# A change to a kernel

A Trainium2 kernel in raw Bass. Each change is traced through the code before it is run; then its result is given, and at the end why.

## The inputs

From the reference program:

~~~python
kernel_name = 'mk_adj_preln_d4_adj_r2_91ec05'
~~~

The reference program's inputs, by name, type and shape:

~~~text
x: float32 [4096, 128]
adj: float32 [4096, 4096]
L0_gnn_W: float32 [128, 128]
L0_gnn_b: float32 [128]
L1_gnn_weight: float32 [128, 128]
L1_gnn_bias: float32 [128]
L2_gnn_W: float32 [128, 128]
L2_gnn_b: float32 [128]
L3_gnn_weights: float32 [128, 128]
~~~

## The kernel

This version passes the check below. Parts that the changes do not touch are left out, as marked.

~~~python
import concourse.bass as bass
from concourse import mybir
from contextlib import ExitStack
FP32 = mybir.dt.float32
FP32R = mybir.dt.float32r
ALU = mybir.AluOpType
ACT = mybir.ActivationFunctionType
N = 4096
F = 128
P = 128
LAYERS = 4
SLAB = 512
SLABS = N // SLAB
TILES = SLAB // P
CHUNKS = N // SLAB
UNIT = 2 * SLAB
LAST = CHUNKS - 1
RING = 7
SPLIT = 4
RING_PER_SLAB = 2 * LAST
UNITS_PER_SLAB = 2 * CHUNKS
LN_EPS = 1e-5
TINY = 1e-15
TINY2 = TINY * TINY
MAXNORM = 1.0 - 1e-5
CLIP = 1.0 - 1e-7
ATANH_MAX = 6.1030338227611125
SERIES_BELOW = 0.25
SERIES = [1.0 / 11, 1.0 / 9, 1.0 / 7, 1.0 / 5, 1.0 / 3]
STEPS_AT = {0: ["stats"], 2: ["sum"], 3: ["ln", "turn_deg"], 4: ["deg1"], 6: ["scale", "own", "own"], 7: ["h"],
            8: ["turn_h", "rows"], 9: ["hT", "evac"], 10: ["times_w"], 11: ["s_next"]}
def first_pass(i):
    below = [(i, c, h) for c in range(i - 1) for h in range(2)] if i < SLABS else []
    late = [(i, i - 1, h) for h in range(2)] if 0 < i < SLABS else []
    above = [(i, c, h) for c in range(i + 1, LAST) for h in range(2)]
    steps, pos, own, turn = [], 0, 0, 0
    while pos <= 11 or below or late or above:
        for name in STEPS_AT.get(pos, []):
            if name in ("stats", "ln", "h", "turn_h", "hT", "times_w", "s_next") and i >= SLABS - 1:
                continue
            if name in ("sum", "turn_deg", "deg1", "scale", "own", "evac") and i == 0:
                continue
            if name == "rows" and i == SLABS:
                continue
            unit = None
            if name == "own":
                unit, own = (i - 1, i - 1, own), own + 1
            steps.append((name, unit))
        mine = late if pos >= 6 and late else below
        if mine and (turn == 0 or not above):
            steps.append(("below", mine.pop(0)))
        elif above:
            steps.append(("above", above.pop(0)))
        elif mine:
            steps.append(("below", mine.pop(0)))
        turn = 1 - turn
        pos += 1
    return steps
FIRST_PASS = [first_pass(i) for i in range(SLABS + 1)]
def ring_order():
    units = [u for steps in FIRST_PASS for name, u in steps if name in ("below", "above")]
    for i in range(SLABS - 3, -1, -1):
        units += [(i, c, h) for c in range(LAST - 1, i, -1) for h in range(2)]
    return units
def split_order():
    units = [u for steps in FIRST_PASS for name, u in steps if name in ("below", "own")]
    for i in range(SLABS - 2, -1, -1):
        units += [(i, c, h) for c in range(LAST, i, -1) for h in range(2)]
    return units
RING0 = ring_order()
SPLIT0 = split_order()
PASS1_RING = 2 * (6 * (SLABS - 1) + LAST)
PASS1_SPLIT = 2 * (SLABS * (SLABS - 1) // 2 + SLABS)
EVACS0 = 2 * SLABS - 1
ABOVE = [u for u in RING0[:PASS1_RING] if u[1] > u[0]]
AT = dict(turn_o=1, x=4, ln=6, h=8, turn_h=7, hT=10, times_w=9, s_next=12)
AT_HYP = dict(turn_o=1, relu=4, post1=5, post2=7, tanh=8, x=9, ln=11, h=12, turn_h=11, hT=14, times_w=13, s_next=15)
AT_HYP0 = dict(turn_o=1, relu=4, post1=4, post2=5, tanh=6, x=6, ln=7, h=8, turn_h=7, hT=9, times_w=9, s_next=11)
GROUPS = [(6, 2), (4, 2), (2, 2), (1, 1), (0, 1)]
PASS2 = len(SPLIT0) - PASS1_SPLIT
POST0 = dict(turn_o=0, x=3, ln=5, h=6, turn_h=5, hT=7, times_w=6, s_next=8)
POST0_LAST = dict(turn_o=1, x=4, ln=5, h=6, turn_h=5, hT=7, times_w=6, s_next=8)
HYP_PAIR = [9, 12, 14, 15, 17, 19]
HYP_ONE = [13, 15, 16, 17, 18, 19]
HYP_LAST = [8, 9, 10, 11, 12, 13]
def schedule():
    at = {}
    for n in range(SLABS):
        base, steps = (7 * n, POST0) if n < SLABS - 1 else (PASS2, POST0_LAST)
        for name, off in steps.items():
            at.setdefault(base + off, []).append((name, n))
    for q, (slab, width) in enumerate(GROUPS):
        n = LAST - slab
        base, offs = (7 * n, HYP_PAIR if width == 2 else HYP_ONE) if slab else (PASS2, HYP_LAST)
        for k, off in enumerate(offs):
            at.setdefault(base + off, []).append((f"hyp{k + 1}", q))
    return at
SCHEDULE = schedule()
def split_index(layer, slab, u):
    return layer * SLABS * UNITS_PER_SLAB + slab * UNITS_PER_SLAB + u
def ring_laps(layer, slab):
    return len(RING0) // RING + (layer - 1) * SLABS * RING_PER_SLAB // RING + slab * (RING_PER_SLAB // RING)
def evac_index(layer, slab):
    return EVACS0 + (layer - 1) * SLABS + slab
def slab0_chunks(layer):
    return list(range(LAST, -1, -1)) if layer == 1 else list(range(CHUNKS))
def place(layer, slab):
    return LAST - slab if layer == 1 else slab
def build(nc, adj, adj_rows, x_in, w_in, bias_in, out):
    ctx = ExitStack()
    with ctx:
        def sb(name, shape, dt=FP32):
            return ctx.enter_context(nc.sbuf_tensor(name, shape, dt))
        def pb(name, shape):
            return ctx.enter_context(nc.psum_tensor(name, shape, FP32))
        def sem(name):
            return ctx.enter_context(nc.semaphore(name))
        raw = sb("raw", [P, RING, UNIT])
        res = sb("res", [P, SLABS, 2 * UNIT])
        diag = sb("diag", [P, 2 * UNIT])
        hi = sb("hi", [P, SPLIT, UNIT], FP32R)
        lo = sb("lo", [P, SPLIT, UNIT], FP32R)
        x = sb("x", [P, N // P, F])
        s_next = sb("s_next", [P, N // P, F])
        s_hi = sb("s_hi", [P, N // P, F], FP32R)
        s_lo = sb("s_lo", [P, N // P, F], FP32R)
        w = sb("w", [P, LAYERS, F])
        bias = sb("bias", [P, 3, F])
        hyp_b = sb("hyp_b", [P, 1, F])
        o_sb = sb("o_sb", [P, SLAB])
        h = sb("h", [P, TILES, F])
        hT = sb("hT", [P, SLAB])
        above = sb("above", [P, 2, TILES, CHUNKS])
        above_sum = sb("above_sum", [P, TILES])
        row_part = o_sb
        ident = sb("ident", [P, P])
        ident_r = sb("ident_r", [P, P], FP32R)
        ones = sb("ones", [P, P])
        mean_r = sb("mean_r", [P, P], FP32R)
        scale_d = sb("scale_d", [P, N // P])
        deg1 = sb("deg1", [P, TILES])
        minus_half = sb("minus_half", [P, TILES])
        half = sb("half", [P, 2, 2 * TILES])
        stats = sb("stats", [P, TILES, 6])
        mv = sb("mv", [P, TILES, 2])
        var_eps = sb("var_eps", [P, TILES])
        rstd = sb("rstd", [P, TILES])
        ln_scale = sb("ln_scale", [P, TILES])
        ln_bias = sb("ln_bias", [P, TILES])
        spare = sb("spare", [P, 1])
        junk_a = sb("junk_a", [P, 2 * TILES, F])
        junk_v = sb("junk_v", [P, 2 * TILES, F])
        sq = sb("sq", [P, 2, 2 * TILES])
        nrm = sb("nrm", [P, 2, 2 * TILES])
        hyp = sb("hyp", [P, 32, 2 * TILES])
        bstat = sb("bstat", [P, 16])
        acc = [pb(f"acc{b}", [P, SLAB]) for b in range(2)]
        row_ps = [pb(f"row_ps{b}", [P, SLAB]) for b in range(2)]
        deg_ps = pb("deg_ps", [P, TILES])
        o_ps = pb("o_ps", [P, TILES, P])
        h_ps = pb("h_ps", [P, SLAB])
        m_ps = pb("m_ps", [P, TILES, F])
        raw_landed = [sem(f"raw_landed{n}") for n in range(RING)]
        res_landed = sem("res_landed")
        diag_landed = sem("diag_landed")
        consts_landed = sem("consts_landed")
        out_landed = sem("out_landed")
        pool_consts = sem("pool_consts")
        act_consts = sem("act_consts")
        dve_consts = sem("dve_consts")
        hi_ready = sem("hi_ready")
        lo_ready = sem("lo_ready")
        unit_used = sem("unit_used")
        s_hi_ready = sem("s_hi_ready")
        s_lo_ready = sem("s_lo_ready")
        acc_free = sem("acc_free")
        row_step = sem("row_step")
        above_ready = sem("above_ready")
        above_summed = sem("above_summed")
        rows_summed = sem("rows_summed")
        deg_ready = sem("deg_ready")
        deg1_ready = sem("deg1_ready")
        d_ready = sem("d_ready")
        o_turned = sem("o_turned")
        relu_ready = sem("relu_ready")
# ... lines 186 to 188 left out
        stats_ready = sem("stats_ready")
        mv_ready = sem("mv_ready")
        var_ready = sem("var_ready")
        rstd_ready = sem("rstd_ready")
        scale_ready = sem("scale_ready")
        ln_ready = sem("ln_ready")
        h_ready = sem("h_ready")
        h_turned = sem("h_turned")
        hT_ready = sem("hT_ready")
        m_ready = sem("m_ready")
        hyp_sq = sem("hyp_sq")
        hyp_step = sem("hyp_step")
        hyp_to_pool = sem("hyp_to_pool")
        hyp_pow = sem("hyp_pow")
        hyp_to_act = sem("hyp_to_act")
        hyp_act = sem("hyp_act")
        m_copied = sem("m_copied")
        hyp_done = sem("hyp_done")
        bias_step = sem("bias_step")
        bias_pow = sem("bias_pow")
        bias_tanh = sem("bias_tanh")
        HYP_TO_ACT = 3 * len(GROUPS)
        HYP_TO_POOL = 2 * len(GROUPS)
        LINKS = {0: 1, 1: 6, 2: 1, 3: 0}
        def rows(t, slab, k=None):
            return t[:, bass.ds(slab * TILES, TILES), :] if k is None else t[:, bass.ds(slab * TILES + k, 1), :]
        def d_of(slab, k=None):
            return scale_d[:, bass.ds(slab * TILES, TILES)] if k is None else scale_d[:, bass.ds(slab * TILES + k, 1)]
        def source0(unit):
            i, c, hh = unit
            if c == LAST:
                return res[:, i, hh * UNIT:(hh + 1) * UNIT], res_landed, 16 * (i + 1)
            if c == i:
                return diag[:, hh * UNIT:(hh + 1) * UNIT], diag_landed, 16 * (i + 1)
            n = RING0.index(unit) if c < i else len(RING0) - 1 - RING0[::-1].index(unit)
            return raw[:, n % RING, :], raw_landed[n % RING], 16 * (n // RING + 1)
        def source(layer, slab, u, chunks):
            c, hh = chunks[u // 2], u % 2
            if c == LAST:
                return res[:, bass.ds(slab, 1), hh * UNIT:(hh + 1) * UNIT], None, None
            r = u - (2 if LAST in chunks[:u // 2] else 0)
            return raw[:, r % RING:r % RING + 1, :], raw_landed[r % RING], (ring_laps(layer, slab) + r // RING + 1) * 16
        def slabs_of(eng, layer, body):
            body(layer, 0, slab0_chunks(layer))
            with eng.Fori(0, (SLABS - 2) // 2) as it:
                body(layer, it * 2 + 1, list(range(CHUNKS)), 1)
                body(layer, it * 2 + 2, list(range(CHUNKS)), 0)
            body(layer, SLABS - 1, list(range(CHUNKS)))
        def table(layer, slab):
            first = isinstance(slab, int) and slab == 0
            if layer == (2 if first else 1):
                return AT_HYP0 if first else AT_HYP
            return AT
        block = ctx.enter_context(nc.Block())
        @block.sync
        def _(sp):
            def load_unit(slot, row, user, used, landed, adj=adj):
                if user is not None:
                    sp.wait_ge(user, used)
                sp.dma_start(raw[:, slot, :], adj[bass.ds(row, P), :]).then_inc(landed, 16)
            def row_of(i, c, hh):
                return ((i * CHUNKS + c) * 2 + hh) * P
            def user_of(n):
                if n < PASS1_RING and RING0[n] in ABOVE:
                    return above_ready, ABOVE.index(RING0[n]) + 1
                return lo_ready, SPLIT0.index(RING0[n]) + 1
            def load0(n):
                user, used = user_of(n - RING) if n >= RING else (None, None)
                above = n < PASS1_RING and RING0[n] in ABOVE
                load_unit(n % RING, row_of(*RING0[n]), user, used, raw_landed[n % RING], adj_rows if above else adj)
            sp.dma_start(x[:], x_in).then_inc(consts_landed, 16)
            sp.dma_start(w[:], w_in).then_inc(consts_landed, 16)
            sp.dma_start(bias[:], bias_in).then_inc(consts_landed, 16)
            for i in range(SLABS):
                ns = [n for n in range(PASS1_RING) if RING0[n][0] == i]
                for k, n in enumerate(ns):
                    if k == RING:
                        both = adj[row_of(i, LAST, 0):row_of(i, LAST, 0) + 2 * P, :].rearrange("(h p) n -> p h n", p=P)
                        sp.dma_start(res[:, i, :].rearrange("p (h n) -> p h n", h=2), both).then_inc(res_landed, 16)
                    load0(n)
                if i < LAST:
                    if i >= 1:
                        sp.wait_ge(lo_ready, SPLIT0.index((i - 1, i - 1, 1)) + 1)
                    both = adj[row_of(i, i, 0):row_of(i, i, 0) + 2 * P, :].rearrange("(h p) n -> p h n", p=P)
                    sp.dma_start(diag[:].rearrange("p (h n) -> p h n", h=2), both).then_inc(diag_landed, 16)
            for n in range(PASS1_RING, len(RING0)):
                load0(n)
            def body(layer, slab, chunks, parity=None):
                skip = 2 if layer == 1 else 0
                first = isinstance(slab, int) and slab == 0
                for r, (c, hh) in enumerate((c, hh) for c in chunks if c != LAST for hh in range(2)):
                    if r >= RING:
                        u = r - RING + (skip if first else 0)
                        user, used = lo_ready, split_index(layer, slab, u) + 1
                    elif first and layer == 1:
                        user, used = user_of(len(RING0) - RING + r)
                    else:
                        user, used = lo_ready, split_index(layer, slab, r + RING + skip) - UNITS_PER_SLAB + 1
                    load_unit(r % RING, slab * (CHUNKS * 2 * P) + (c * 2 + hh) * P, user, used, raw_landed[r % RING])
            for layer in range(1, LAYERS):
                slabs_of(sp, layer, body)
        @block.scalar
        def _(act):
            def split_hi(src, landed, value, g, slot):
                if landed is not None:
                    act.wait_ge(landed, value)
                if not isinstance(g, int) or g >= SPLIT:
                    act.wait_ge(unit_used, g - SPLIT + 1)
                nc.scalar.copy(hi[:, slot:slot + 1, :] if len(src.shape) == 3 else hi[:, slot, :], src).then_inc(hi_ready, 1)
            def free_acc(units, bank, dst):
                act.wait_ge(unit_used, units)
                nc.scalar.copy(dst, acc[bank][:]).then_inc(acc_free, 1)
            def squares(src, kind, at):
                for k in range(TILES):
                    last = nc.scalar.activation(junk_a[:, kind * TILES + k, :], src[:, k:k + 1, :], ACT.Square,
                                                accum_out=sq[:, kind, at + k:at + k + 1])
                return last
            def h_step(p, slab):
                act.wait_ge(ln_ready, p + 1)
                if not isinstance(p, int) or p >= 1:
                    act.wait_ge(h_turned, p)
                for k in range(TILES):
                    last = nc.scalar.activation(h[:, k:k + 1, :], rows(x, slab, k), ACT.Relu,
                                                bias=ln_bias[:, k:k + 1], scale=ln_scale[:, k:k + 1])
                last.then_inc(h_ready, 1)
            def hT_step(p):
                act.wait_ge(h_turned, p + 1)
                if not isinstance(p, int) or p >= 1:
                    act.wait_ge(m_ready, p)
                nc.scalar.copy(hT[:], h_ps[:]).then_inc(hT_ready, 1)
            def s_next_step(p, slab, seen):
                act.wait_ge(m_ready, p + 1)
                if seen is not None:
                    act.wait_ge(s_lo_ready, seen)
                nc.scalar.copy(rows(s_next, slab), m_ps[:]).then_inc(m_copied, 1)
            def split_s(layer, slab):
                m = layer * SLABS + place(layer, slab)
                if layer == 1:
                    act.wait_ge(hyp_done, place(layer, slab) + 1)
                else:
                    act.wait_ge(m_copied, m + 1)
                nc.scalar.copy(rows(s_hi, slab), rows(s_next, slab)).then_inc(s_hi_ready, 1)
            def after(n, slab, at, table, layer):
                p = n + SLABS
# ... lines 333 to 344 left out
                if at == table["h"]:
                    h_step(p, slab)
                if at == table["hT"]:
                    hT_step(p)
                if at == table["s_next"]:
                    s_next_step(p, slab, layer * SLABS)
            def scheduled(t):
                for name, n in SCHEDULE.get(t, []):
# ... lines 353 to 356 left out
                    else:
                        q = n
                        w4 = GROUPS[q][1] * TILES
                        V = lambda i: hyp[:, i, 0:w4]
                    if name == "h":
# ... lines 362 to 365 left out
                        squares(h, 0, half_at).then_inc(hyp_sq, 1)
                    if name == "hT":
                        hT_step(p)
                    if name == "s_next":
                        s_next_step(p, slab, SLABS)
                        act.wait_ge(m_copied, p + 1)
                        squares(rows(s_next, slab), 1, half_at).then_inc(hyp_sq, 1)
                    if name == "hyp2":
                        act.wait_ge(hyp_to_act, 3 * q + 1)
                        nc.scalar.activation(V(1), V(0), ACT.Ln, bias=1.0)
                        nc.scalar.activation(V(2), V(0), ACT.Ln, bias=1.0, scale=-1.0).then_inc(hyp_act, 1)
                    if name == "hyp3":
                        act.wait_ge(hyp_to_act, 3 * q + 2)
# ... lines 379 to 383 left out
                    if name == "hyp6":
                        act.wait_ge(hyp_to_act, 3 * q + 3)
                        for k in range(w4):
                            sk = rows(s_next, GROUPS[q][0], k)
                            last = nc.scalar.activation(sk, sk, ACT.Copy, scale=hyp[:, 24, k:k + 1])
                        last.then_inc(hyp_act, 1)
            act.wait_ge(pool_consts, 2)
            nc.scalar.copy(ident_r[:], ident[:])
            nc.scalar.mul(mean_r[:], ones[:], 1.0 / P).then_inc(act_consts, 1)
            act.wait_ge(consts_landed, 48)
            nc.scalar.activation(junk_a[:, 0, :], bias[:, 1, :], ACT.Square, accum_out=bstat[:, 0:1]).then_inc(bias_step, 1)
            act.wait_ge(bias_step, 3)
            nc.scalar.activation(bstat[:, 4:5], bstat[:, 3:4], ACT.Tanh).then_inc(bias_tanh, 1)
            def split0(g):
                src, landed, value = source0(SPLIT0[g])
                split_hi(src, landed, value, g, g % SPLIT)
            h_step(0, 0)
            hT_step(0)
            s_next_step(0, 0, None)
            for i in range(SLABS + 1):
                for name, unit in FIRST_PASS[i]:
                    if name in ("below", "own"):
                        split0(SPLIT0.index(unit))
                    if name == "above":
# ... lines 408 to 435 left out
            def body(layer, slab, chunks, parity=None):
                first = isinstance(slab, int) and slab == 0
                if isinstance(slab, int):
                    parity = slab % 2
                n = layer * SLABS + slab - 1
                prev, lay = (LAST, layer) if first else (slab - 1, layer + 1)
                for u in range(UNITS_PER_SLAB):
                    if first and u % 2 == 0:
                        split_s(layer, chunks[u // 2])
                    src, landed, value = source(layer, slab, u, chunks)
                    split_hi(src, landed, value, split_index(layer, slab, u), u % SPLIT)
                    if first and layer == 1:
                        scheduled(PASS2 + u)
                        continue
                    if u == 3:
                        act.wait_ge(o_turned, n)
                        free_acc(split_index(layer, slab, 0), parity, o_sb[:])
                    if lay < LAYERS:
                        after(n, prev, u, table(layer, slab), lay)
                    elif u == AT["h"]:
                        send(n, prev)
            def send(n, slab):
                act.wait_ge(x_ready, n + 1)
                act.dma_start(out[:, bass.ds(slab * TILES, TILES), :], rows(x, slab)).then_inc(out_landed, 16)
            for layer in range(1, LAYERS):
                slabs_of(act, layer, body)
# ... lines 462 to 467 left out
        def _(dve):
            steps = {}
            def link(s, ins, base=0):
                steps[s.name] = steps.get(s.name, 0) + 1
                ins.then_inc(s, 1)
                dve.wait_ge(s, base + steps[s.name])
            def split_lo(src, g, slot):
                dve.wait_ge(hi_ready, g + 1)
                flat = len(src.shape) == 2
                hs = hi[:, slot, :] if flat else hi[:, slot:slot + 1, :]
                ls = lo[:, slot, :] if flat else lo[:, slot:slot + 1, :]
                last = nc.vector.tensor_tensor(ls, src, hs.bitcast(FP32), ALU.subtract)
                last.then_inc(lo_ready, 1)
                return last
            def x_step(n, slab, layer):
# ... lines 483 to 517 left out
            def carry_wait():
                nc.vector.memset(spare[:], 0.0)
            def post1_step(n):
                dve.wait_ge(relu_ready, 2 * (n - SLABS) + 2)
                nc.vector.tensor_scalar(sq[:, :, 0:TILES], sq[:, :, 0:TILES], TINY2, None,
                                        ALU.max).then_inc(hyp_to_pool, 1)
# ... lines 524 to 536 left out
            def stats_step(p, slab, xr):
# ... lines 538 to 548 left out
                dve.wait_ge(mv_ready, p + 1)
                nc.vector.tensor_scalar(var_eps[:], mv[:, :, 1], LN_EPS, None, ALU.add).then_inc(var_ready, 1)
            def ln_step(p, slab, layer):
                dve.wait_ge(rstd_ready, p + 1)
                if not isinstance(p, int) or p >= 1:
                    dve.wait_ge(h_ready, p)
                if layer == 2:
                    nc.vector.tensor_tensor(ln_scale[:], rstd[:], d_of(slab), ALU.mult).then_inc(scale_ready, 1)
                else:
                    nc.vector.tensor_copy(ln_scale[:], rstd[:]).then_inc(scale_ready, 1)
                dve.wait_ge(scale_ready, p + 1)
                nc.vector.scalar_tensor_tensor(ln_bias[:], mv[:, :, 0], -1.0, ln_scale[:], ALU.mult,
                                               ALU.mult).then_inc(ln_ready, 1)
            done = {"steps": 0, "seen": 0}
            def do(ins):
                ins.then_inc(hyp_step, 1)
                done["steps"] += 1
                return done["steps"]
            def needs(step):
                if step > done["seen"]:
                    dve.wait_ge(hyp_step, step)
                    done["seen"] = step
            def tt(o, a, b, op, need=0):
                needs(need)
                return do(nc.vector.tensor_tensor(o, a, b, op))
            def ts(o, a, s1, op0, need=0, s2=None, op1=None):
                needs(need)
                return do(nc.vector.tensor_scalar(o, a, s1, s2, op0, *([] if op1 is None else [op1])))
            def stt(o, a, s, b, op0, op1, need=0):
                needs(need)
                return do(nc.vector.scalar_tensor_tensor(o, a, s, b, op0, op1))
            def hyper(q, step):
                slab, width = GROUPS[q]
                w4 = width * TILES
                V = lambda i: hyp[:, i, 0:w4]
# ... lines 584 to 610 left out
                if step == 4:
# ... lines 612 to 615 left out
                    a = tt(V(12), V(11), V(11), ALU.mult)
                    b = ts(V(14), V(13), 2.0, ALU.mult, b, 1.0, ALU.add)
                    a = tt(V(15), V(12), V(5), ALU.mult, need=a)
                    b = stt(V(19), V(14), y2, V(11), ALU.add, ALU.mult, need=b)
                    c = stt(V(13), V(15), y2, V(14), ALU.mult, ALU.add, need=a)
                    a = ts(V(12), V(15), -1.0, ALU.mult, a, 1.0, ALU.add)
                    c = ts(V(22), V(13), TINY, ALU.max, need=c)
                    needs(c)
# ... lines 624 to 629 left out
                    a = tt(V(22), V(14), V(14), ALU.mult)
                    b = stt(V(27), V(13), 2.0, V(19), ALU.mult, ALU.add, need=b)
                    a = tt(V(28), V(22), V(5), ALU.mult, need=a)
                    b = tt(V(29), V(27), V(15), ALU.mult, need=b)
                    a = tt(V(30), V(29), V(28), ALU.add, need=b)
                    needs(a)
                    nc.vector.tensor_scalar(V(17), V(30), TINY2, None, ALU.max).then_inc(hyp_to_pool, 1)
                    dve.wait_ge(hyp_to_pool, 2 * q + 2)
                    a = ts(V(12), V(17), SERIES[0], ALU.mult)
                    for coef in SERIES[1:]:
                        a = stt(V(12), V(12), coef, V(17), ALU.add, ALU.mult, need=a)
                    ts(V(11), V(12), 1.0, ALU.add, need=a)
                if step == 5:
                    needs(done["steps"])
                    dve.wait_ge(hyp_pow, 2 * q + 2)
                    c = do(nc.vector.reciprocal(V(19), V(18)))
                    dve.wait_ge(hyp_act, 4 * q + 3)
                    a = stt(V(22), V(21), -0.5, V(20), ALU.mult, ALU.add)
                    a = stt(V(23), V(22), ATANH_MAX, V(19), ALU.min, ALU.mult, need=a)
                    b = tt(V(12), V(11), V(23), ALU.subtract, need=a)
                    b = stt(V(13), V(18), SERIES_BELOW, V(12), ALU.is_lt, ALU.mult, need=b)
                    b = tt(V(22), V(13), V(23), ALU.add, need=b)
                    tt(V(25), V(22), V(15), ALU.mult, need=b)
                    nc.vector.tensor_tensor(V(24), V(22), V(14), ALU.mult).then_inc(hyp_to_act, 1)
                if step == 6:
                    needs(done["steps"])
                    dve.wait_ge(hyp_act, 4 * q + 4)
                    for k in range(w4):
                        sk = rows(s_next, slab, k)
                        last = nc.vector.scalar_tensor_tensor(sk, hyp_b[:], hyp[:, 25, k:k + 1], sk, ALU.mult, ALU.add)
                        if k % TILES == TILES - 1:
                            last.then_inc(hyp_done, 1)
            def scheduled(t):
                for name, n in SCHEDULE.get(t, []):
                    if name == "x":
                        x_step(n, LAST - n, 1)
                        stats_step(n + SLABS, LAST - n, n + 1)
                    if name == "ln":
                        ln_step(n + SLABS, LAST - n, 1)
                    if name[:3] == "hyp":
                        hyper(n, int(name[3]))
            def after(n, slab, at, table, layer):
                p = n + SLABS
                if at == table.get("post1"):
                    post1_step(n)
                if at == table.get("post2"):
                    post2_step(n)
                if at == table["x"]:
                    x_step(n, slab, layer)
                    if layer < LAYERS:
                        stats_step(p, slab, n + 1)
                if layer < LAYERS and at == table["ln"]:
                    ln_step(p, slab, layer)
            def split_s(layer, slab):
                m = layer * SLABS + place(layer, slab)
                dve.wait_ge(s_hi_ready, m + 1)
                nc.vector.tensor_tensor(rows(s_lo, slab), rows(s_next, slab), rows(s_hi, slab).bitcast(FP32),
                                        ALU.subtract).then_inc(s_lo_ready, 1)
            nc.vector.memset(half[:], 0.5)
            nc.vector.memset(minus_half[:], -0.5).then_inc(dve_consts, 1)
            dve.wait_ge(bias_step, 1)
            nc.vector.tensor_scalar(bstat[:, 1:2], bstat[:, 0:1], TINY2, None, ALU.max).then_inc(bias_step, 1)
            dve.wait_ge(bias_pow, 1)
            nc.vector.tensor_scalar(bstat[:, 3:4], bstat[:, 2:3], 1.0, None, ALU.mult).then_inc(bias_step, 1)
            dve.wait_ge(bias_step, 3)
            nc.vector.reciprocal(bstat[:, 5:6], bstat[:, 3:4]).then_inc(bias_step, 1)
            dve.wait_ge(bias_tanh, 1)
            nc.vector.tensor_scalar(bstat[:, 6:7], bstat[:, 4:5], MAXNORM, None, ALU.min).then_inc(bias_step, 1)
            dve.wait_ge(bias_step, 5)
            nc.vector.tensor_tensor(bstat[:, 7:8], bstat[:, 6:7], bstat[:, 5:6], ALU.mult).then_inc(bias_step, 1)
            dve.wait_ge(bias_step, 6)
            nc.vector.tensor_scalar(hyp_b[:, 0, :], bias[:, 1, :], bstat[:, 7:8], None, ALU.mult).then_inc(bias_step, 1)
            dve.wait_ge(bias_step, 7)
            nc.vector.scalar_tensor_tensor(junk_v[:, 0, :], hyp_b[:, 0, :], 1.0, hyp_b[:, 0, :], ALU.mult, ALU.mult,
                                           accum_out=bstat[:, 8:9]).then_inc(bias_step, 1)
            dve.wait_ge(bias_step, 8)
            nc.vector.tensor_scalar(bstat[:, 9:10], bstat[:, 8:9], -1.0, 1.0, ALU.mult, ALU.add).then_inc(bias_step, 1)
            dve.wait_ge(bias_step, 9)
            dve.wait_ge(consts_landed, 48)
            stats_step(0, 0, None)
            ln_step(0, 0, 0)
            def add_rows(src, landed, value, fresh=False, final=False):
                dve.wait_ge(landed, value)
                a, b = src[:, 0:SLAB], src[:, SLAB:UNIT]
                if fresh:
                    link(row_step, nc.vector.tensor_tensor(row_part[:], a, b, ALU.add))
                    return
                link(row_step, nc.vector.tensor_tensor(row_part[:], row_part[:], a, ALU.add))
                last = nc.vector.tensor_tensor(row_part[:], row_part[:], b, ALU.add)
                if final:
                    last.then_inc(rows_summed, 1)
                else:
                    link(row_step, last)
            def split0(g):
                src, _, _ = source0(SPLIT0[g])
                split_lo(src, g, g % SPLIT)
            for i in range(SLABS + 1):
                for name, unit in FIRST_PASS[i]:
                    if name in ("below", "own"):
                        split0(SPLIT0.index(unit))
                    if name == "stats":
                        stats_step(i + 1, i + 1, None)
                    if name == "ln":
                        ln_step(i + 1, i + 1, 0)
                    if name == "scale":
                        dve.wait_ge(s_hi_ready, i)
                        for k in range(TILES):
                            last = nc.vector.scalar_tensor_tensor(
                                rows(s_lo, i - 1, k), rows(s_next, i - 1, k), d_of(i - 1, k),
                                rows(s_hi, i - 1, k).bitcast(FP32), ALU.mult, ALU.subtract)
                        last.then_inc(s_lo_ready, 1)
                    if name == "rows":
                        for hh in range(2):
                            add_rows(res[:, i, hh * UNIT:(hh + 1) * UNIT], res_landed, 16 * (i + 1), fresh=hh == 0)
                    if name == "sum":
                        k = i - 1
                        if k >= 1:
                            below = [SPLIT0.index(u) for n, u in FIRST_PASS[k] if n == "below"]
                            dve.wait_ge(unit_used, max(below) + 1)
                            last = nc.vector.tensor_tensor(row_part[:], row_part[:], row_ps[k % 2][:], ALU.add)
                            if k == LAST:
                                last.then_inc(rows_summed, 1)
                            else:
                                link(row_step, last)
                        if k < LAST:
                            for hh in range(2):
                                add_rows(diag[:, hh * UNIT:(hh + 1) * UNIT], diag_landed, 16 * (k + 1), final=hh == 1)
                        if k < LAST - 1:
                            dve.wait_ge(above_ready, sum(2 * (LAST - 1 - j) for j in range(k + 1)))
                            nc.vector.tensor_reduce(above_sum[:], above[:, k % 2, :, k + 1:LAST], mybir.AxisListType.X,
                                                    ALU.add).then_inc(above_summed, 1)
                    if name == "deg1":
                        dve.wait_ge(deg_ready, i)
                        if i - 1 < LAST - 1:
                            dve.wait_ge(above_summed, i)
                            nc.vector.scalar_tensor_tensor(deg1[:], deg_ps[:], 1.0, above_sum[:], ALU.add,
                                                           ALU.add).then_inc(deg1_ready, 1)
                        else:
                            nc.vector.tensor_scalar(deg1[:], deg_ps[:], 1.0, None, ALU.add).then_inc(deg1_ready, 1)
            def second_unit(gg):
                split0(gg)
                for e in range(SLABS, EVACS0 - 1):
                    slab = SLABS - 2 - (e - SLABS)
                    end = PASS1_SPLIT + (LAST - slab) * (SLABS - slab)
                    if gg == end + SPLIT - 2:
                        join(e, slab, end)
            def join(e, slab, units):
                dve.wait_ge(unit_used, units)
                part = rows(s_next, slab).rearrange("p t f -> p (t f)")
                nc.vector.tensor_tensor(part, part, acc[e % 2][:], ALU.add).then_inc(acc_free, 1)
            dve.wait_ge(acc_free, SLABS)
            for u in range(PASS2):
                second_unit(PASS1_SPLIT + u)
                scheduled(u)
            def body(layer, slab, chunks, parity=None):
                n = layer * SLABS + slab - 1
                first = isinstance(slab, int) and slab == 0
                prev, lay = (LAST, layer) if first else (slab - 1, layer + 1)
                for u in range(UNITS_PER_SLAB):
                    if first and u % 2 == 0:
                        split_s(layer, chunks[u // 2])
                    src, _, value = source(layer, slab, u, chunks)
                    split_lo(src, split_index(layer, slab, u), u % SPLIT)
                    if first and layer == 1:
                        if u == 2:
                            join(EVACS0 - 1, 0, len(SPLIT0))
                        scheduled(PASS2 + u)
                    else:
                        after(n, prev, u, table(layer, slab), lay)
# ... lines 799 to 802 left out
        def _(pe):
            def contract(bank, c, hh, slot, first, last_unit, g, rows_to=None, rowsum=None):
                pe.wait_ge(lo_ready, g + 1)
                for t in range(2):
                    j = c * TILES + hh * 2 + t
                    a, b = hi[:, slot, t * SLAB:(t + 1) * SLAB], lo[:, slot, t * SLAB:(t + 1) * SLAB]
                    nc.tensor.matmul(acc[bank][:], s_hi[:, j, :], a, start=first and t == 0, stop=False)
# ... lines 810 to 817 left out
                return last
            def turn_o(n, slab, own, src):
                pe.wait_ge(x_ready, n) if not isinstance(n, int) or n >= 1 else None
                for k in range(TILES):
                    last = nc.tensor.matmul(o_ps[:, k, :], src(k), ident[:], is_transpose=True, start=k == 0,
                                            stop=(not own) and k == TILES - 1)
                if own:
                    flat = o_ps[:].rearrange("p t f -> p (t f)")
                    nc.tensor.matmul(flat, ident_r[:], rows(s_hi, slab).rearrange("p t f -> p (t f)"), start=False, stop=False)
                    last = nc.tensor.matmul(flat, ident_r[:], rows(s_lo, slab).rearrange("p t f -> p (t f)"), start=False, stop=True)
                last.then_inc(o_turned, 1)
            def turn_h(p):
                pe.wait_ge(h_ready, p + 1)
                if not isinstance(p, int) or p >= 1:
                    pe.wait_ge(hT_ready, p)
                for k in range(TILES):
                    last = nc.tensor.matmul(h_ps[:, k * P:(k + 1) * P], h[:, k, :], ident[:], is_transpose=True,
                                            start=k == 0, stop=k == TILES - 1)
                last.then_inc(h_turned, 1)
            def times_w(p, layer):
                pe.wait_ge(hT_ready, p + 1)
                if not isinstance(p, int) or p >= 1:
                    pe.wait_ge(m_copied, p)
                for k in range(TILES):
                    last = nc.tensor.matmul(m_ps[:, k, :], hT[:, k * P:(k + 1) * P], w[:, layer, :],
                                            start=k == 0, stop=k == TILES - 1)
                last.then_inc(m_ready, 1)
            def after(n, slab, at, table, layer):
                if at == table["turn_o"]:
                    pe.wait_ge(acc_free, EVACS0 - SLABS + n + 1)
                    turn_o(n, slab, layer == 3, lambda k: o_sb[:, k * P:(k + 1) * P])
                if layer < LAYERS and at == table["turn_h"]:
                    turn_h(n + SLABS)
                if layer < LAYERS and at == table["times_w"]:
                    times_w(n + SLABS, layer)
            def scheduled(t):
                for name, n in SCHEDULE.get(t, []):
                    slab = LAST - n
                    if name == "turn_o":
                        pe.wait_ge(acc_free, SLABS + n)
                        turn_o(n, slab, True, lambda k: s_next[:, slab * TILES + k, :])
                    if name == "turn_h":
                        turn_h(n + SLABS)
                    if name == "times_w":
                        times_w(n + SLABS, 1)
            pe.wait_ge(pool_consts, 2)
            pe.wait_ge(consts_landed, 48)
            turn_h(0)
            times_w(0, 0)
            pe.wait_ge(act_consts, 1)
            for i in range(SLABS + 1):
                below = [u for name, u in FIRST_PASS[i] if name == "below"]
                for name, unit in FIRST_PASS[i]:
                    if name == "below":
                        g = SPLIT0.index(unit)
                        if unit == below[0] and i >= 2:
                            pe.wait_ge(acc_free, i - 1)
                            pe.wait_ge(rows_summed, i - 1)
                        contract(i % 2, unit[1], unit[2], g % SPLIT, unit == below[0], False, g, row_ps[i % 2],
                                 0 if unit == below[0] else 2 if unit == below[-1] else 1)
                    if name == "own":
                        g = SPLIT0.index(unit)
                        pe.wait_ge(s_lo_ready, i)
                        contract((i - 1) % 2, i - 1, unit[2], g % SPLIT, i == 1 and unit[2] == 0, unit[2] == 1, g)
                    if name == "turn_h":
                        turn_h(i + 1)
                    if name == "times_w":
                        times_w(i + 1, 0)
                    if name == "turn_deg":
                        pe.wait_ge(rows_summed, i)
                        if i >= 2:
                            pe.wait_ge(deg1_ready, i - 1)
# ... lines 890 to 893 left out
            def second_unit(gg):
                i, c, hh = SPLIT0[gg]
                e = SLABS + (SLABS - 2 - i)
                if c == LAST and hh == 0:
                    pe.wait_ge(acc_free, e - 1)
                end = c == i + 1 and hh == 1
                contract(e % 2, c, hh, gg % SPLIT, c == LAST and hh == 0, end, gg)
# ... lines 901 to 903 left out
            def body(layer, slab, chunks, parity=None):
                if isinstance(slab, int):
                    parity = slab % 2
                bank = 1 - parity
                first = isinstance(slab, int) and slab == 0
                n = layer * SLABS + slab - 1
                prev, lay = (LAST, layer) if first else (slab - 1, layer + 1)
                pe.wait_ge(acc_free, evac_index(layer, slab) - 1)
                for u in range(UNITS_PER_SLAB):
                    c = chunks[u // 2]
                    if first and u % 2 == 0:
                        pe.wait_ge(s_lo_ready, layer * SLABS + u // 2 + 1)
                    contract(bank, c, u % 2, u % SPLIT, u == 0, u == UNITS_PER_SLAB - 1, split_index(layer, slab, u))
                    if first and layer == 1:
                        scheduled(PASS2 + u)
                    else:
                        after(n, prev, u, table(layer, slab), lay)
# ... lines 921 to 924 left out
        def _(pool):
# ... lines 926 to 929 left out
            pool.wait_ge(dve_consts, 1)
            pool.wait_ge(bias_step, 2)
            nc.gpsimd.tensor_tensor(bstat[:, 2:3], bstat[:, 1:2], half[:, 0, 0:1], ALU.pow).then_inc(bias_pow, 1)
            def d_step(i):
                pool.wait_ge(deg1_ready, i + 1)
                nc.gpsimd.tensor_tensor(d_of(i), deg1[:], minus_half[:], ALU.pow).then_inc(d_ready, 1)
            def rstd_step(p):
                pool.wait_ge(var_ready, p + 1)
                nc.gpsimd.tensor_tensor(rstd[:], var_eps[:], minus_half[:], ALU.pow).then_inc(rstd_ready, 1)
# ... lines 939 to 966 left out
def kernel(x, adj, L0_gnn_W, L0_gnn_b, L1_gnn_weight, L1_gnn_bias, L2_gnn_W, L2_gnn_b, L3_gnn_weights):
# ... lines 968 to 983 left out
    aps = [nc.dram_tensor(k, v.shape, FP32, kind="ExternalInput").ap() for k, v in arrays.items()]
    out = nc.dram_tensor("out_rows", (P, N // P, F), FP32, kind="ExternalOutput").ap()
# ... lines 986 to 990 left out
~~~

## The check

Each version is built for the chip and then run in the instruction-level simulator with its race detector on. The run must end, and the outputs must be finite and agree with the reference within bounds. A version can fail by a data race, a semaphore race, a deadlock, NaN or inf, wrong values, a read of memory that it has not written, or a refusal by the build. The simulator fills memory that was never written with NaN and refuses most reads of bytes that still belong to an earlier tile. The race detector takes semaphore waits and drains, with what follows from them, as order. Queue order serves between TensorE's matmuls and transposes, except in the row-tile case below; on another engine it does not order a compute instruction's write after an earlier compute instruction's read, whatever the distance. It also counts as data races, when nothing orders them, two engines on one PSUM bank and 32-partition quadrant, reads included; two matmuls from different row tiles of one tiling mode into one bank and quadrant; and two Pool instructions in which different Q7 cores both read or both write the same 16 partitions, the cores being counted from each operand's start partition. A wait on an engine's compute instruction covers its earlier compute instructions. Most reads of SBUF or PSUM bytes last written under another tensor's name are refused, padding included.

## Change 1, to the kernel above

~~~diff
--- before.py
+++ after.py
@@ -27,8 +27,8 @@
 ATANH_MAX = 6.1030338227611125
 SERIES_BELOW = 0.25
 SERIES = [1.0 / 11, 1.0 / 9, 1.0 / 7, 1.0 / 5, 1.0 / 3]
-STEPS_AT = {0: ["stats"], 2: ["sum"], 3: ["ln", "turn_deg"], 4: ["deg1"], 6: ["scale", "own", "own"], 7: ["h"],
-            8: ["turn_h", "rows"], 9: ["hT", "evac"], 10: ["times_w"], 11: ["s_next"]}
+STEPS_AT = {0: ["stats"], 1: ["sum"], 2: ["turn_deg"], 3: ["deg1", "ln"], 5: ["rows"], 7: ["h", "scale", "own", "own"],
+            8: ["turn_h"], 9: ["hT", "own_rows"], 10: ["times_w", "evac"], 11: ["s_next"]}
 def first_pass(i):
     below = [(i, c, h) for c in range(i - 1) for h in range(2)] if i < SLABS else []
     late = [(i, i - 1, h) for h in range(2)] if 0 < i < SLABS else []
@@ -40,13 +40,13 @@
                 continue
             if name in ("sum", "turn_deg", "deg1", "scale", "own", "evac") and i == 0:
                 continue
-            if name == "rows" and i == SLABS:
+            if name == "rows" and i == SLABS or name == "own_rows" and i >= LAST:
                 continue
             unit = None
             if name == "own":
                 unit, own = (i - 1, i - 1, own), own + 1
             steps.append((name, unit))
-        mine = late if pos >= 6 and late else below
+        mine = late if pos >= 7 and late else below
         if mine and (turn == 0 or not above):
             steps.append(("below", mine.pop(0)))
         elif above:
@@ -117,7 +117,9 @@
             return ctx.enter_context(nc.semaphore(name))
         raw = sb("raw", [P, RING, UNIT])
         res = sb("res", [P, SLABS, 2 * UNIT])
-        diag = sb("diag", [P, 2 * UNIT])
+        diag0 = sb("diag0", [P, 2 * UNIT])
+        diag1 = sb("diag1", [P, 2 * UNIT])
+        diag = [diag0, diag1]
         hi = sb("hi", [P, SPLIT, UNIT], FP32R)
         lo = sb("lo", [P, SPLIT, UNIT], FP32R)
         x = sb("x", [P, N // P, F])
@@ -148,8 +150,8 @@
         ln_scale = sb("ln_scale", [P, TILES])
         ln_bias = sb("ln_bias", [P, TILES])
         spare = sb("spare", [P, 1])
-        junk_a = sb("junk_a", [P, 2 * TILES, F])
-        junk_v = sb("junk_v", [P, 2 * TILES, F])
+        junk_a = diag1[:, 0:UNIT].rearrange("p (t f) -> p t f", f=F)
+        junk_v = diag1[:, UNIT:2 * UNIT].rearrange("p (t f) -> p t f", f=F)
         sq = sb("sq", [P, 2, 2 * TILES])
         nrm = sb("nrm", [P, 2, 2 * TILES])
         hyp = sb("hyp", [P, 32, 2 * TILES])
@@ -219,7 +221,7 @@
             if c == LAST:
                 return res[:, i, hh * UNIT:(hh + 1) * UNIT], res_landed, 16 * (i + 1)
             if c == i:
-                return diag[:, hh * UNIT:(hh + 1) * UNIT], diag_landed, 16 * (i + 1)
+                return diag[i % 2][:, hh * UNIT:(hh + 1) * UNIT], diag_landed, 16 * (i + 1)
             n = RING0.index(unit) if c < i else len(RING0) - 1 - RING0[::-1].index(unit)
             return raw[:, n % RING, :], raw_landed[n % RING], 16 * (n // RING + 1)
         def source(layer, slab, u, chunks):
@@ -265,12 +267,14 @@
                     if k == RING:
                         both = adj[row_of(i, LAST, 0):row_of(i, LAST, 0) + 2 * P, :].rearrange("(h p) n -> p h n", p=P)
                         sp.dma_start(res[:, i, :].rearrange("p (h n) -> p h n", h=2), both).then_inc(res_landed, 16)
+                        if i < LAST:
+                            if i == 1:
+                                sp.wait_ge(bias_step, 8)
+                            if i >= 2:
+                                sp.wait_ge(lo_ready, SPLIT0.index((i - 2, i - 2, 1)) + 1)
+                            both = adj[row_of(i, i, 0):row_of(i, i, 0) + 2 * P, :].rearrange("(h p) n -> p h n", p=P)
+                            sp.dma_start(diag[i % 2][:].rearrange("p (h n) -> p h n", h=2), both).then_inc(diag_landed, 16)
                     load0(n)
-                if i < LAST:
-                    if i >= 1:
-                        sp.wait_ge(lo_ready, SPLIT0.index((i - 1, i - 1, 1)) + 1)
-                    both = adj[row_of(i, i, 0):row_of(i, i, 0) + 2 * P, :].rearrange("(h p) n -> p h n", p=P)
-                    sp.dma_start(diag[:].rearrange("p (h n) -> p h n", h=2), both).then_inc(diag_landed, 16)
             for n in range(PASS1_RING, len(RING0)):
                 load0(n)
             def body(layer, slab, chunks, parity=None):
@@ -741,19 +745,17 @@
                     if name == "rows":
                         for hh in range(2):
                             add_rows(res[:, i, hh * UNIT:(hh + 1) * UNIT], res_landed, 16 * (i + 1), fresh=hh == 0)
+                    if name == "own_rows":
+                        for hh in range(2):
+                            add_rows(diag[i % 2][:, hh * UNIT:(hh + 1) * UNIT], diag_landed, 16 * (i + 1),
+                                     final=i == 0 and hh == 1)
                     if name == "sum":
                         k = i - 1
                         if k >= 1:
                             below = [SPLIT0.index(u) for n, u in FIRST_PASS[k] if n == "below"]
                             dve.wait_ge(unit_used, max(below) + 1)
-                            last = nc.vector.tensor_tensor(row_part[:], row_part[:], row_ps[k % 2][:], ALU.add)
-                            if k == LAST:
-                                last.then_inc(rows_summed, 1)
-                            else:
-                                link(row_step, last)
-                        if k < LAST:
-                            for hh in range(2):
-                                add_rows(diag[:, hh * UNIT:(hh + 1) * UNIT], diag_landed, 16 * (k + 1), final=hh == 1)
+                            nc.vector.tensor_tensor(row_part[:], row_part[:], row_ps[k % 2][:],
+                                                    ALU.add).then_inc(rows_summed, 1)
                         if k < LAST - 1:
                             dve.wait_ge(above_ready, sum(2 * (LAST - 1 - j) for j in range(k + 1)))
                             nc.vector.tensor_reduce(above_sum[:], above[:, k % 2, :, k + 1:LAST], mybir.AxisListType.X,
~~~

### Trace

1. Hunks in order.
 - `STEPS_AT`: "sum" 2→1, "turn_deg" 3→2, "deg1" 4→3 ahead of "ln", "rows" 8→5, "scale"/"own" 6→7 after "h", "evac" 9→10; "own_rows" is new at 9.
 - `first_pass`: "own_rows" only for i < 7; late units from position 7.
 - Buffers: `diag` becomes `diag0`/`diag1`; `junk_a`/`junk_v` become views of `diag1`.
 - `source0` picks `diag[i % 2]`.
 - SP: the diag load moves to `k == RING`, with waits on `bias_step` 8 (i=1) and `lo_ready` of (i-2,i-2,1).
 - DVE: diagonal rows are added in "own_rows"; "sum" adds only `row_ps` and increments `rows_summed`.

2. Space and shapes. UNIT=1024, so each diag buffer is 2048*4 = 8192 bytes. The removed junk buffers were 2*4*128*4 = 4096 bytes each. Growth is 0. `diag1[:, 0:UNIT]` becomes [P,8,128], matching indices `kind * TILES + k` up to 7. The junk views are SBUF outputs of ACT and DVE, which both engines may write.

3. Unit counts. Step i=0 has 12 above units; i=1..6 have 2i below/late units plus 2(6-i) above, again 12; i=7 has 14. The total, 98, equals `PASS1_RING`. Splits: 56 below plus 16 own = 72 = `PASS1_SPLIT`. For i=1, positions 0–7 take above units, 8 and 10 late ones, 9 and 11 above ones. For i=7, below units take 0–6, late ones 7 and 8, below ones 9–13. Every step has more than 7 ring units, so `k == RING` fires each time. Late units come after both "own" entries, where PE waits `s_lo_ready` i. The tables hold.

4. Does the `diag1` load at i=1 overwrite startup junk in use? `bias_step` counts: ACT Square 1, max 2, multiply 3, reciprocal 4, min 5, `bstat[:, 7:8]` 6, `hyp_b` 7, junk_v write 8. Value 8 covers both junk writes. That chain depends on constants, Pool and ACT startup, none of which needs `diag1`. The wait closes both race and cycle.

5. Later diag reuse. The load for i=2 overwrites slab 0 data. Its readers are `own_rows` at step 0, ACT's split and DVE's `split_lo` at step 1. SP waits for `lo_ready` of (0,0,1); DVE waited `hi_ready` for it, and `own_rows` is earlier on DVE. The same holds at i=3 for slab 1, and at i=6 for slab 4. Slab 7 uses `res`; the condition `i < LAST` skips its diag.

6. Squares into `diag1` after the first pass. Its last data is slab 5, split at step 6. ACT's later split waits on `unit_used`, after PE's `lo_ready` wait, order ACT behind both engines' reads. DVE's junk writes follow later `hi_ready` waits, which come through the same chain and so cover DVE's own old reads too. The name remains diag1. How the left-out ACT first-pass lines use scratch is not shown and is not guessed.

7. The row sum. For k=0, "rows" at 5 is fresh, then "own_rows" at 9 with final gives `rows_summed`=1. At step 1 "sum" skips the row_ps part and only reduces above. For k=3, rows and own_rows at step 3, then sum at step 4 gives 4. For k=7, rows only, then sum at step 8 gives 8. PE's wait `rows_summed, i` matches each. Non-final additions go through `link(row_step, ...)`, so the chain of writes is waited.

8. `row_part` is read by turn_deg at 2. Can "rows" at 5 overwrite it early? "deg1" at 3 has `dve.wait_ge(deg_ready, i)`. It closes. At i=0 there is no earlier reader.

9. PSUM. "sum" waits `unit_used` for the last below unit of step k, then reads `row_ps[k % 2]`. PE returns to that bank at step k+2, after `rows_summed` k+1, now incremented by that very read. Steps k and k+1 use different banks. Accumulator reuse keeps `acc_free` i-1, from the evac at step i-1; "evac" at 10 still follows "own" at 7.

10. "deg1" now precedes "ln", so the `rstd_ready` wait no longer stands before it. Does DVE overwrite `deg1` while Pool reads it? At step i-1 DVE's scale waits `s_hi_ready` i-1, whose ACT producer needs d for slab i-2, hence Pool's finished read; the ACT lines are left out, but DVE itself reads `d_of` there. Both `var_ready` and `deg1_ready` are raised before ln waits, so either Pool order runs. `above_sum` rewriting at the next step comes after ln's own `scale_ready` wait. mv rewriting at step 1 follows the row_step links of step 0.

11. Deadlock. DVE's sum at step i needs PE units of step i-1 (from i=2), whose lows are already issued, and ACT's above units through step i-1 where it reduces `above`. PE turn_deg needs that sum. ACT's h needs ln at 3 and h_turned from step i-1; scale needs deg1 at 3. SP's diag load i waits for a split in step i-1, while own_rows i comes at step i. `res` i is issued after load 12i+6, whose slot user was unit 12i-1 of step i-1, before rows i. No cycle appears.

12. `diag_landed` shared by two loads: can diag1's increments help meet DVE's wait for 16? Load 18 waits `above_ready` 12, and step 0 gives ACT no printed dependence on `own_rows` 0. If both loads may then be in flight, there is an opening: the Trainium skill's DMA page warns that a shared count can pass before the first transfer has landed. For i≥2 a preceding last unit that is "above" leaves the same opening. The old full-consumption wait through `lo_ready` of i-1 is gone.

13. How the check weighs that. `res_landed` in the kernel before the change has the same form: res 0 and res 1 go out on the same SP queue, res 1 gated by `above_ready` 12, while DVE waits for 16 at step 0. That version ran clean under the detector, evidence that it accepts the `res_landed` counts in that form. On silicon the doubt remains.

14. Weighing. Data order, counts and space close. The riskiest new access is the `diag1` load over the junk views, closed by `sp.wait_ge(bias_step, 8)`; the remaining doubts are the shared `diag_landed` and unseen scratch use in the first pass. The forecast is that the version passes, with a semaphore race as the main alternative.

Verdict before the run: it passes the check (chance of passing: 72 in 100).

### Result

The version passed the check.

## Why change 1 passed

A near version failed with a data race:

~~~text
RaceCondition: Single-core race (core 0)
READ(s_hi) without proper synchronization with prior op WRITE(s_hi) which is Activation instruction #58, but this READ is only synchronized with Activation instructions through #53.
Prior Instruction I-1501 : ACT Activation wait:S[d_ready]>=1 out=[dt.float32r@s_hi_set:[[4096, 128], [1, 128]]] in=[dt.float32@s_next_set:[[4096, 128], [1, 128]], 0, dt.float32@scale_d_set:[[32, 128], [1, 1]], 0] func=ActivationFunctionType.Copy 
[cut]
~~~

From that version to this one:

~~~diff
--- before.py
+++ after.py
@@ -47,5 +47,5 @@
                 unit, own = (i - 1, i - 1, own), own + 1
             steps.append((name, unit))
-        mine = late if pos >= 6 and late else below
+        mine = late if pos >= 7 and late else below
         if mine and (turn == 0 or not above):
             steps.append(("below", mine.pop(0)))
~~~

The riskiest place is the order of the late units against "own" in `FIRST_PASS`. A late unit `(i, i - 1, h)` makes PE read `s_hi[:, j, :]` of slab i-1, and `contract` itself waits only for `lo_ready`. The producer is covered by `pe.wait_ge(s_lo_ready, i)`, which stands only at "own". This change moves "own" from position 6 to 7. Within a position the named steps are appended before the ring unit, so `mine = late if pos >= 7 and late else below` keeps every late unit behind that wait. At i=1 the late units fall at positions 8 and 10, and at i=7 at 7 and 8.

The near version differs only in `pos >= 6`. At position 6 `turn` is 0, so `(1, 0, 0)` is taken ahead of "own". Its matmul would read slab 0 of `s_hi` with no wait on the scaling. The message fits: the unsynchronized write is the ACT Copy that waits for `d_ready` 1 and scales `s_next` into `s_hi` by `scale_d`, instruction #58, while the reader is ordered only through #53. The reader is likely a PE matmul of that unit, since the message does not print it. The deciding rule, that a cross-engine read needs a semaphore wait covering its writer, comes from the check and the message.

The trace in hindsight. The forecast was right. Step 3 decided it: "Late units come after both "own" entries, where PE waits `s_lo_ready` i" is exactly what the near version breaks. Its counts hold on recount: 7·12+14 = 98 ring units and 56+16 = 72 splits. One sentence of step 12 is false: that for i≥2 a preceding last unit that is "above" leaves the same opening. For i=2 to 4 the last unit of step i-1 is "above", but its second late unit stands at position 10, so load 12i+5 waits for that unit's `lo_ready`, which DVE raises only after the `diag_landed` wait of "own_rows" i-1 at position 9; for i=5 and 6 the last unit is itself "below". For the loads of slabs 0 and 1, load 18 reuses the slot of unit 11, hence `above_ready` 12. Whether that leaves step 12's opening rests partly on left-out ACT lines. Step 13 is an inference about the detector; the pass shows that this program's `diag_landed` counts are accepted. Whether the diag loads of slabs 0 and 1 can fill each other's count on a chip remains open, as the DMA page warns; not run. Step 6 left first-pass scratch use unseen, and the pass settles it for the checker only.

To carry over. When schedule positions are moved in a table, check that every consumer relying on a wait made by one step, here late units relying on the `s_lo_ready` wait at "own", still comes after it, including within the same position and when `turn` selects early.
